# A change to a kernel

A Trainium2 kernel in raw Bass. Each change is traced through the code before it is run; then its result is given, and at the end why.

## The inputs

From the reference program:

~~~python
kernel_name = 'mk_macaron_d1_jaxref_r8_aa5e2f'
~~~

The reference program's inputs, by name, type and shape:

~~~text
L0_attn_u: float32 [8, 1024, 128]
L0_attn_pre_norm_w: float32 [128]
L0_attn_in_proj_w: float32 [384, 128]
L0_attn_short_w: float32 [384, 1, 3]
L0_attn_short_b: float32 [384]
L0_attn_log_poles: float32 [128, 16, 1]
L0_attn_residues: float32 [128, 16]
L0_attn_D_skip: float32 [128]
L0_attn_out_proj_w: float32 [128, 128]
L0_attn_post_norm_w: float32 [128]
L0_attn_l1_w: float32 [336, 128]
L0_attn_l2_w: float32 [336, 128]
L0_attn_l3_w: float32 [128, 336]
L0_ffn_W1: float32 [512, 128]
L0_ffn_b1: float32 [512]
L0_ffn_W2: float32 [128, 512]
L0_ffn_b2: float32 [128]
~~~

## The kernel

This version passes the check below. Parts that the changes do not touch are left out, as marked.

~~~python
from contextlib import ExitStack
import concourse.bass as bass
from concourse import mybir
F32 = mybir.dt.float32
F16 = mybir.dt.float16
BF16 = mybir.dt.bfloat16
ALU = mybir.AluOpType
ACT = mybir.ActivationFunctionType
AX_X = mybir.AxisListType.X
P = 128
B, L, D = 8, 1024, 128
FF = 512
NF = FF // P
S = 16
K = 3
GF = 336
GP = 112
NG = GF // GP
TILES = B * L // P
CH = L // P
T4 = 4
BT = T4 * P
NB = TILES // T4
DG = P // S
NGR = D // DG
TAB = NGR * P
HW = 2 * P
LN_EPS = 1e-5
RMS_EPS = 1e-6
MIX_C = 2 * D
def after(eng, sem, count):
    if not (isinstance(count, int) and count <= 0):
        eng.wait_ge(sem, count)
def each_block(eng, step, peel_front, peel_back=2):
    for i in range(peel_front):
        step(i, i % 2, i)
    with eng.Fori(peel_front // 2, (NB - peel_back) // 2) as pair:
        step(pair * 2, 0, None)
        step(pair * 2 + 1, 1, None)
    for i in range(NB - peel_back, NB):
        step(i, i % 2, i)
def macaron_kernel(nc, x, w1t, b1c, w2t, bias_rows, pre_w, wint, short_rows, short_bc, poles, residues,
                   dskip, wot, post_w, l12t, l3t, out):
    with ExitStack() as ctx:
        def sb(name, shape, dt):
            return ctx.enter_context(nc.sbuf_tensor(name, shape, dt))
        def sem(name):
            return ctx.enter_context(nc.semaphore(name))
        xres = sb("xres", [P, TILES, D], F32)
        xv = sb("xv", [P, D, TILES], F32)
        x2T = sb("x2T", [P, B * L], F32)
        ring = sb("toeplitz_ring", [P, 4, DG, P], F32)
# ... lines 53 to 56 left out
        ones_b = sb("ones_b", [P, P], BF16)
        w1 = sb("w1", [P, FF], F16)
        w2 = sb("w2", [P, NF, D], F16)
        b1 = sb("b1", [P, NF], F32)
        brow = sb("brow", [P, MIX_C + D], BF16)
        wk_hi = sb("wk_hi", [P, K, 3 * D], F16)
        wk_lo = sb("wk_lo", [P, K, 3 * D], F16)
# ... lines 64 to 84 left out
        xn = sb("xn", [P, 2, T4, P], F32)
        xnT_hi = sb("xnT_hi", [P, 2, BT], F16)
        xnT_lo = sb("xnT_lo", [P, 2, BT], F16)
        h32 = sb("h32", [P, 2, BT], F32)
        h_hi = sb("h_hi", [P, 2, NF, BT], F16)
        h_lo = sb("h_lo", [P, 2, NF, BT], F16)
        bnst = sb("bnst", [P, 2, T4, 6], F32)
# ... lines 92 to 97 left out
        mv2 = sb("mv2", [P, 2, 6, T4], F32)
        ms = sb("ms", [P, 2, 7, T4], F32)
        vt = sb("vt", [P, 2, 2, P], F32)
        qs = sb("qs", [P, 2, P], F32)
        vs = sb("vs", [P, 2, P], F32)
        ssum = sb("ssum", [P, 2, TILES], F32)
        dk = sb("dk", [P, 2, TILES], F32)
        state = sb("state", [P, 2, TILES], F32)
        ss = sb("ss", [P, 2, T4], F32)
        rr = sb("rr", [P, 2, 3, T4], F32)
# ... lines 108 to 117 left out
        q_all, v_all = vq[:, 0:TAB], vq[:, TAB:2 * TAB]
        gm = h_hi[:, :, :, :].rearrange("p a b c -> p (a b c)").bitcast(F32).rearrange(
            "p (a d t) -> p a d t", a=4, d=DG)[:, 0:2]
# ... lines 121 to 125 left out
        y_sb = vq[:, 2 * BT:4 * BT].rearrange("p (a t d) -> p a t d", a=2, t=T4)
        g1 = vq[0:GP, 4 * BT:6 * BT].rearrange("p (a t) -> p a t", a=2)
        yst, zm, zT_hi, zT_lo = xin, xn, xnT_hi, xnT_lo
        bank = [ctx.enter_context(nc.psum_tensor(f"bank{n}", [P, BT], F32)) for n in range(8)]
        ps_xnT, ps_up, ps_down, ps_inT = bank[0], bank[1:3], bank[3], bank[4]
        ps_mix, ps_x2 = bank[5:7], bank[7]
        ps_state, ps_conv = bank[0:2], bank[2:4]
        ps_yT, ps_proj, ps_l1, ps_zT, ps_l2, ps_l3 = bank[0], bank[1], bank[2:4], bank[4], bank[5:7], bank[7]
        hpad = nc.dram_tensor("impulse", [D, HW], F32, kind="Internal")
        ffn_w_loaded, mix_w_loaded, x_loaded = sem("ffn_w_loaded"), sem("mix_w_loaded"), sem("x_loaded")
        impulse_stored, out_stored = sem("impulse_stored"), sem("out_stored")
        toeplitz_loaded = [sem(f"toeplitz_loaded{s}") for s in range(4)]
        cleared = sem("cleared")
# ... lines 139 to 143 left out
        ternary_ready = sem("ternary_ready")
# ... lines 145 to 147 left out
        ffn_T, ffn_hi, ffn_lo, up_done, gelu_done, hid_lo, down_done, resid_done = (
            sem("ffn_T"), sem("ffn_hi"), sem("ffn_lo"), sem("up_done"), sem("gelu_done"), sem("hid_lo"),
            sem("down_done"), sem("resid_done"))
        mix_bn, mix_stats, mix_step, mix_normed, mix_T, mix_hi, mix_lo = (
            sem("mix_bn"), sem("mix_stats"), sem("mix_step"), sem("mix_normed"), sem("mix_T"), sem("mix_hi"),
            sem("mix_lo"))
        mix_mm, v_copied, xv_done, x2_mm, x2_stored = (
            sem("mix_mm"), sem("v_copied"), sem("xv_done"), sem("x2_mm"), sem("x2_stored"))
        tab_ready, state_mm, masked_done, summed, decay_ready, scanned, carry_ready, conv_mm, y_stored = (
            sem("tab_ready"), sem("state_mm"), sem("masked_done"), sem("summed"), sem("decay_ready"),
            sem("scanned"), sem("carry_ready"), sem("conv_mm"), sem("y_stored"))
        y_staged, y_T, gated, proj_mm, u_centred, u_ready, y_sum, squared = (
            sem("y_staged"), sem("y_T"), sem("gated"), sem("proj_mm"), sem("u_centred"), sem("u_ready"),
            sem("y_sum"), sem("squared"))
        z_var, z_rstd, z_ready, xy_done, z_T, z_hi, z_lo = (
            sem("z_var"), sem("z_rstd"), sem("z_ready"), sem("xy_done"), sem("z_T"), sem("z_hi"), sem("z_lo"))
        l12_mm, g1_done, glu_done, l3_mm, mixed = (
            sem("l12_mm"), sem("g1_done"), sem("glu_done"), sem("l3_mm"), sem("mixed"))
        block = ctx.enter_context(nc.Block())
        def tiles_of(t, i):
            return t[:, bass.ds(i * T4, T4), :]
        def per_tile(stat):
            return stat.unsqueeze(2).to_broadcast([P, T4, D])
        @block.sync
        def _(sp):
            sp.dma_start(tiles_of(xres, 0), x[:, 0:T4, :]).then_inc(x_loaded, 16)
            for dst, src in ((w1s, w1t), (w2s, w2t), (b1[:], b1c)):
                sp.dma_start(dst, src).then_inc(ffn_w_loaded, 16)
            for dst, src in ((brs, bias_rows), (prew[:], pre_w), (wins, wint), (srows, short_rows),
                             (sbx2[:], short_bc), (lp[:], poles), (res[:], residues), (dsk[:], dskip),
                             (wo[:], wot), (postw[:], post_w), (l12s, l12t), (l3[:], l3t)):
                sp.dma_start(dst, src).then_inc(mix_w_loaded, 16)
            with sp.Fori(1, NB) as i:
                sp.wait_ge(x_loaded, i * 16)
                sp.dma_start(tiles_of(xres, i), x[:, bass.ds(i * T4, T4), :]).then_inc(x_loaded, 16)
            sp.wait_ge(impulse_ready, 1)
            sp.dma_start(hpad.ap().rearrange("(g p) w -> p g w", p=DG), hp).then_inc(impulse_stored, 16)
            sp.wait_ge(impulse_stored, 16)
            for g in range(NGR):
                after(sp, conv_mm, g - 3)
                src = bass.AP(hpad, g * DG * HW, [[1, P], [HW, DG], [1, P]])
                sp.dma_start(ring[:, g % 4, :, :], src).then_inc(toeplitz_loaded[g % 4], 16)
            with sp.Fori(0, NB) as i:
                sp.wait_ge(resid_done, i + (NB + 1))
                sp.dma_start(out[:, bass.ds(i * T4, T4), :], tiles_of(xres, i)).then_inc(out_stored, 16)
            sp.wait_ge(out_stored, 16 * NB)
        @block.tensor
        def _(pe):
# ... lines 196 to 212 left out
            def ffn_transpose(n, par):
                pe.wait_ge(ffn_normed, n + 1)
                after(pe, ffn_lo, n)
                for t in range(T4):
                    last = pe.transpose(ps_xnT[:, t * P:(t + 1) * P], xn[:, par, t, :], ident[:])
                last.then_inc(ffn_T, 1)
            def ffn_up(n, par, f):
                if f == 0:
                    pe.wait_ge(ffn_lo, n + 1)
                after(pe, gelu_done, n * NF + f - 1)
                o = ps_up[f % 2][:]
                pe.matmul(o, w1[:, f * P:(f + 1) * P], xnT_hi[:, par, :], start=True, stop=False)
                pe.matmul(o, w1[:, f * P:(f + 1) * P], xnT_lo[:, par, :], start=False, stop=True)\
                    .then_inc(up_done, 1)
            def ffn_down(n, par):
                pe.wait_ge(hid_lo, n * NF + NF)
                after(pe, resid_done, n)
                for t in range(T4):
                    o = ps_down[:, t * P:(t + 1) * P]
                    pe.matmul(o, ones_b[:], brow[:, MIX_C:MIX_C + D], start=True, stop=False)
                    for f in range(NF):
                        cut = slice(t * P, (t + 1) * P)
                        pe.matmul(o, h_hi[:, par, f, cut], w2[:, f, :], start=False, stop=False)
                        last = pe.matmul(o, h_lo[:, par, f, cut], w2[:, f, :], start=False, stop=f == NF - 1)
                last.then_inc(down_done, 1)
            def mix_transpose(i, par):
                pe.wait_ge(mix_normed, i + 1)
                after(pe, mix_lo, i)
                for t in range(T4):
                    last = pe.transpose(ps_inT[:, t * P:(t + 1) * P], xin[:, par, t, :], ident[:])
                last.then_inc(mix_T, 1)
            def mix_project(j, par, pair):
                if pair == 0:
                    pe.wait_ge(mix_lo, j + 1)
                after(pe, xv_done, j * 2 + (pair - 1))
                for a in range(2):
                    o = ps_mix[pair][:, a * MIX_C:(a + 1) * MIX_C]
                    pe.matmul(o, ones_b[:], brow[:, 0:MIX_C], start=True, stop=False)
                    for k in range(K):
                        at = par * BT + (2 * pair + a) * P + k
                        hi, lo = xinT_hi[:, at:at + P], xinT_lo[:, at:at + P]
                        pe.matmul(o, hi, wk_hi[:, k, D:3 * D], start=False, stop=False)
                        pe.matmul(o, hi, wk_lo[:, k, D:3 * D], start=False, stop=False)
                        last = pe.matmul(o, lo, wk_hi[:, k, D:3 * D], start=False, stop=k == K - 1)
                last.then_inc(mix_mm, 1)
            def mix_project_x2(j, par):
                after(pe, x2_stored, j)
                for k in range(K):
                    at = par * BT + k
                    pe.matmul(ps_x2[:], wk_hi[:, k, 0:D], xinT_hi[:, at:at + BT], start=k == 0, stop=False)
                    pe.matmul(ps_x2[:], wk_hi[:, k, 0:D], xinT_lo[:, at:at + BT], start=False, stop=False)
                    last = pe.matmul(ps_x2[:], wk_lo[:, k, 0:D], xinT_hi[:, at:at + BT], start=False,
                                     stop=k == K - 1)
                last.then_inc(x2_mm, 1)
            ffn_transpose(0, 0)
            def step(i, par, known):
                ffn_up(i, par, 0)
                ffn_up(i, par, 1)
                if known != NB - 1:
                    ffn_transpose(i + 1, 1 - par)
                if known is None or known >= 2:
                    mix_project(i - 2, par, 0)
                ffn_up(i, par, 2)
                if known is None or known >= 2:
                    mix_project(i - 2, par, 1)
                ffn_up(i, par, 3)
                if known is None or known >= 2:
                    mix_project_x2(i - 2, par)
                ffn_down(i, par)
                if known != 0:
                    mix_transpose(i - 1, 1 - par)
            each_block(pe, step, 4)
            mix_transpose(NB - 1, 1)
            for j in (NB - 2, NB - 1):
                mix_project(j, j % 2, 0)
                mix_project(j, j % 2, 1)
                mix_project_x2(j, j % 2)
            pe.wait_ge(xv_done, 2 * NB)
            pe.wait_ge(resid_done, NB)
            def group_rhs(g):
                return xv[:, bass.ds(g * DG, DG), :].rearrange("p a b -> p (a b)")
            def conv_state(g, s):
                pe.wait_ge(tab_ready, g + 1)
                after(pe, masked_done, g - 1)
                pe.matmul(ps_state[s % 2][:], vs[:, s % 2, :], group_rhs(g), start=True, stop=True)\
                    .then_inc(state_mm, 1)
            def conv_out(g, s, turn):
                pe.wait_ge(carry_ready, g + 1)
                after(pe, y_stored, g - 1)
                o = ps_conv[s % 2]
                pe.matmul(o[:], qs[:, s % 2, :], gm[:, s % 2, :, :].rearrange("p d t -> p (d t)"),
                          start=True, stop=True, skip_group_check=True)
                pe.wait_ge(toeplitz_loaded[s], turn * 16 + 16)
                for c in range(DG):
                    last = pe.matmul(o[:, c * TILES:(c + 1) * TILES], ring[:, s, c, :],
                                     xv[:, bass.ds(g * DG + c, 1), :].rearrange("p a b -> p (a b)"),
                                     start=False, stop=True, skip_group_check=True)
                last.then_inc(conv_mm, 1)
            conv_state(0, 0)
            for s in range(4):
                conv_state(s + 1, (s + 1) % 4)
                conv_out(s, s, 0)
            with pe.Fori(1, NGR // 4 - 1) as turn:
                for s in range(4):
                    conv_state(turn * 4 + (s + 1), (s + 1) % 4)
                    conv_out(turn * 4 + s, s, turn)
            for s in range(4):
                g = NGR - 4 + s
                if g + 1 < NGR:
                    conv_state(g + 1, (s + 1) % 4)
                conv_out(g, s, NGR // 4 - 1)
            def y_transpose(i, par):
                pe.wait_ge(y_staged, i + 1)
                after(pe, gated, i)
                for t in range(T4):
                    last = pe.transpose(ps_yT[:, t * P:(t + 1) * P], yst[:, par, t, :], flip[:])
                last.then_inc(y_T, 1)
            def project_out(i, par):
                pe.wait_ge(gated, i + 1)
                after(pe, y_sum, i)
                for t in range(T4):
                    last = pe.matmul(ps_proj[:, t * P:(t + 1) * P], yxT[:, par, t * P:(t + 1) * P], wo[:],
                                     start=True, stop=True)
                last.then_inc(proj_mm, 1)
            def z_transpose(i, par):
                pe.wait_ge(z_ready, i + 1)
                after(pe, z_lo, i)
                for t in range(T4):
                    last = pe.transpose(ps_zT[:, t * P:(t + 1) * P], zm[:, par, t, :], ident[:])
                last.then_inc(z_T, 1)
            def gate_up(i, par, f):
                if f == 0:
                    pe.wait_ge(z_lo, i + 1)
                b = (NG * par + f) % 2
                after(pe, glu_done, i * NG + (f - 1))
                for m, ps in ((f, ps_l1[b]), (NG + f, ps_l2[b])):
                    o = ps[0:GP, :]
                    pe.matmul(o, l12_hi[:, m, :], zT_hi[:, par, :], start=True, stop=False)
                    pe.matmul(o, l12_hi[:, m, :], zT_lo[:, par, :], start=False, stop=False)
                    last = pe.matmul(o, l12_lo[:, m, :], zT_hi[:, par, :], start=False, stop=True)
                last.then_inc(l12_mm, 1)
            def gate_down(i, par):
                pe.wait_ge(glu_done, i * NG + NG)
                after(pe, mixed, i)
                for t in range(T4):
                    for f in range(NG):
                        last = pe.matmul(ps_l3[:, t * P:(t + 1) * P], gg[:, par, f, t * P:(t + 1) * P],
                                         l3[:, f, :], start=f == 0, stop=f == NG - 1)
                last.then_inc(l3_mm, 1)
            pe.wait_ge(masked_done, NGR)
            pe.wait_ge(y_stored, NGR)
# ... lines 364 to 367 left out
            def step(i, par, known):
                gate_up(i, par, 0)
                if known is None or known < NB - 2:
                    y_transpose(i + 2, par)
                gate_up(i, par, 1)
                if known != 0:
                    gate_down(i - 1, 1 - par)
                if known is None or known < NB - 2:
                    project_out(i + 2, par)
                gate_up(i, par, 2)
                if known != NB - 1:
                    z_transpose(i + 1, 1 - par)
            each_block(pe, step, 2)
            gate_down(NB - 1, 1)
            pe.wait_ge(gated, NB)
            pe.wait_ge(y_sum, NB)
            pe.wait_ge(glu_done, NG * NB)
            ffn_transpose(NB, 0)
            def step(i, par, known):
                ffn_up(i + NB, par, 0)
                ffn_up(i + NB, par, 1)
                if known != 0:
                    ffn_down(i + (NB - 1), 1 - par)
                if known != NB - 1:
                    ffn_transpose(i + (NB + 1), 1 - par)
                ffn_up(i + NB, par, 2)
                ffn_up(i + NB, par, 3)
            each_block(pe, step, 2)
            ffn_down(2 * NB - 1, 1)
        @block.scalar
        def _(act):
            act.wait_ge(ffn_w_loaded, 48)
# ... lines 400 to 404 left out
            for q in range(4):
                act.wait_ge(pow_T, q + 1)
                act.activation(v_all[:, q * BT:(q + 1) * BT], bank[4 + q][:], ACT.Copy).then_inc(tables_ready, 1)
            def ffn_split_hi(n, par):
                act.wait_ge(ffn_T, n + 1)
                act.activation(xnT_hi[:, par, :], ps_xnT[:], ACT.Copy).then_inc(ffn_hi, 1)
            def ffn_gelu(n, par, f):
                act.wait_ge(up_done, n * NF + f + 1)
                after(act, hid_lo, n * NF + f - 1)
                act.activation(h32[:, f % 2, :], ps_up[f % 2][:], ACT.Gelu, bias=b1[:, f:f + 1])
                act.activation(h_hi[:, par, f, :], ps_up[f % 2][:], ACT.Gelu, bias=b1[:, f:f + 1])\
                    .then_inc(gelu_done, 1)
            def mix_split_hi(i, par):
                act.wait_ge(mix_T, i + 1)
                act.activation(xinT_hi[:, 2 + par * BT:2 + (par + 1) * BT], ps_inT[:], ACT.Copy)\
                    .then_inc(mix_hi, 1)
            def copy_v(j, pair):
                act.wait_ge(mix_mm, j * 2 + (pair + 1))
                after(act, xv_done, j * 2 + (pair - 1))
                act.activation(vt[:, pair, :, :], ps_mix[pair][:].rearrange("p (a c) -> p a c", a=2)[:, :, D:2 * D],
                               ACT.Copy).then_inc(v_copied, 1)
            def store_x2(j):
                act.wait_ge(x2_mm, j + 1)
                act.activation(x2T[:, bass.ds(j * BT, BT)], ps_x2[:], ACT.Identity, bias=sbx2[:, 0:1])\
                    .then_inc(x2_stored, 1)
            ffn_split_hi(0, 0)
            def step(i, par, known):
                ffn_gelu(i, par, 0)
                ffn_gelu(i, par, 1)
                if known != NB - 1:
                    ffn_split_hi(i + 1, 1 - par)
                if known is None or known >= 2:
                    copy_v(i - 2, 0)
                ffn_gelu(i, par, 2)
                if known is None or known >= 2:
                    copy_v(i - 2, 1)
                ffn_gelu(i, par, 3)
                if known is None or known >= 2:
                    store_x2(i - 2)
                if known != 0:
                    mix_split_hi(i - 1, 1 - par)
            each_block(act, step, 4)
            mix_split_hi(NB - 1, 1)
            for j in (NB - 2, NB - 1):
                copy_v(j, 0)
                copy_v(j, 1)
                store_x2(j)
            def store_y(g, s):
                act.wait_ge(conv_mm, g + 1)
                act.activation(xv[:, bass.ds(g * DG, DG), :],
                               ps_conv[s % 2][:].rearrange("p (c t) -> p c t", c=DG), ACT.Copy).then_inc(y_stored, 1)
            with act.Fori(0, NGR // 2) as turn:
                for s in range(2):
                    store_y(turn * 2 + s, s)
            def square(i, par):
                act.wait_ge(y_sum, i + 1)
                after(act, z_T, i - 1)
                for t in range(T4):
                    last = act.activation(zm[:, par, t, :], y_sb[:, par, t, :], ACT.Square,
                                          accum_out=ss[:, par, t:t + 1])
                last.then_inc(squared, 1)
            def z_split_hi(i, par):
                act.wait_ge(z_T, i + 1)
                act.activation(zT_hi[:, par, :], ps_zT[:], ACT.Copy).then_inc(z_hi, 1)
            def gate_gelu(i, par, f):
                b = (NG * par + f) % 2
                act.wait_ge(l12_mm, i * NG + (f + 1))
                after(act, glu_done, i * NG + (f - 1))
                act.activation(g1[:, b, :], ps_l1[b][0:GP, :], ACT.Gelu_apprx_tanh).then_inc(g1_done, 1)
# ... lines 474 to 476 left out
            def step(i, par, known):
                gate_gelu(i, par, 0)
                gate_gelu(i, par, 1)
                if known is None or known < NB - 2:
                    square(i + 2, par)
                gate_gelu(i, par, 2)
                if known != NB - 1:
                    z_split_hi(i + 1, 1 - par)
            each_block(act, step, 2)
            ffn_split_hi(NB, 0)
            def step(i, par, known):
                ffn_gelu(i + NB, par, 0)
                ffn_gelu(i + NB, par, 1)
                if known != NB - 1:
                    ffn_split_hi(i + (NB + 1), 1 - par)
                ffn_gelu(i + NB, par, 2)
                ffn_gelu(i + NB, par, 3)
            each_block(act, step, 2)
        @block.vector
        def _(dve):
            chain = [0]
            def link(ins):
                chain[0] += 1
                ins.then_inc(dve_step, 1)
                dve.wait_ge(dve_step, chain[0])
# ... lines 502 to 562 left out
            def stats(n, par, buf, agg, sems, tile_block):
# ... lines 564 to 578 left out
                dve.scalar_tensor_tensor(m[:, 1, :], m[:, 4, :], 1.0 / D, m[:, 5, :], ALU.mult, ALU.add)\
                    .then_inc(out_sem, 1)
            def ffn_stat(n, i, par):
                after(dve, ffn_normed, n - 1)
                stats(n, par, bnst, mv, (ffn_bn, ffn_square, ffn_stats), i)
            def ffn_split_lo(n, par):
                dve.wait_ge(ffn_hi, n + 1)
                dve.tensor_tensor(xnT_lo[:, par, :], ps_xnT[:], xnT_hi[:, par, :], ALU.subtract).then_inc(ffn_lo, 1)
            def hidden_lo(n, par, f):
                dve.wait_ge(gelu_done, n * NF + f + 1)
                dve.tensor_tensor(h_lo[:, par, f, :], h32[:, f % 2, :], h_hi[:, par, f, :], ALU.subtract)\
                    .then_inc(hid_lo, 1)
            def ffn_residual(n, i):
                dve.wait_ge(down_done, n + 1)
                xb = tiles_of(xres, i).rearrange("p t d -> p (t d)")
                dve.scalar_tensor_tensor(xb, ps_down[:], 0.5, xb, ALU.mult, ALU.add).then_inc(resid_done, 1)
            def mix_stat(i, par):
                stats(i, par, bnst2, mv2, (mix_bn, mix_square, mix_stats), i)
            def mix_split_lo(i, par):
                dve.wait_ge(mix_hi, i + 1)
                cut = slice(2 + par * BT, 2 + (par + 1) * BT)
                dve.tensor_tensor(xinT_lo[:, cut], ps_inT[:], xinT_hi[:, cut], ALU.subtract).then_inc(mix_lo, 1)
            def gate_x1_v(j, pair):
                dve.wait_ge(v_copied, j * 2 + (pair + 1))
                dve.tensor_tensor(xv[:, :, bass.ds(j * T4 + 2 * pair, 2)],
                                  ps_mix[pair][:].rearrange("p (a c) -> p c a", a=2)[:, 0:D, :],
                                  vt[:, pair, :, :].rearrange("p a c -> p c a"), ALU.mult).then_inc(xv_done, 1)
# ... lines 606 to 609 left out
            def step(i, par, known):
                if known is None or known < NB - 2:
                    dve.wait_ge(x_loaded, i * 16 + 48)
                    ffn_stat(i + 2, i + 2, par)
                hidden_lo(i, par, 0)
                hidden_lo(i, par, 1)
                if known != NB - 1:
                    ffn_split_lo(i + 1, 1 - par)
                if known is None or known >= 2:
                    gate_x1_v(i - 2, 0)
                hidden_lo(i, par, 2)
                if known is None or known >= 2:
                    gate_x1_v(i - 2, 1)
                hidden_lo(i, par, 3)
                ffn_residual(i, i)
                dve.wait_ge(resid_done, i + 1)
                after(dve, mix_normed, i - 1)
                if known != 0:
                    mix_split_lo(i - 1, 1 - par)
                mix_stat(i, par)
            each_block(dve, step, 4)
            mix_split_lo(NB - 1, 1)
            for j in (NB - 2, NB - 1):
                gate_x1_v(j, 0)
                gate_x1_v(j, 1)
            mask_cols = sel[:].unsqueeze(2).to_broadcast([P, DG, TILES])
            dve.wait_ge(hid_lo, NF * NB)
            dve.wait_ge(down_done, NB)
            dve.memset(gm, 0.0).then_inc(dve_step, 1)
            chain[0] += 1
            dve.wait_ge(dve_step, chain[0])
# ... lines 641 to 666 left out
            def stage_y(i, par):
                after(dve, y_T, i - 1)
                dve.tensor_copy(yst[:, par, :, :], xv[:, :, bass.ds(i * T4, T4)].rearrange("p d t -> p t d"))\
                    .then_inc(y_staged, 1)
            def gate_y(i, par):
                dve.wait_ge(y_T, i + 1)
                after(dve, proj_mm, i - 1)
                dve.tensor_tensor(yxT[:, par, :], ps_yT[:], x2T[:, bass.ds(i * BT, BT)], ALU.mult)\
                    .then_inc(gated, 1)
            def sum_y(i, par):
                dve.wait_ge(proj_mm, i + 1)
                dve.wait_ge(u_ready, i + 1)
                after(dve, xy_done, i - 1)
                dve.tensor_tensor(y_sb[:, par, :, :], ps_proj[:].rearrange("p (t d) -> p t d", t=T4),
                                  u_sb[:, par, :, :], ALU.add).then_inc(y_sum, 1)
            def z_split_lo(i, par):
                dve.wait_ge(z_hi, i + 1)
                dve.tensor_tensor(zT_lo[:, par, :], ps_zT[:], zT_hi[:, par, :], ALU.subtract).then_inc(z_lo, 1)
            def glu(i, par, f):
                b = (NG * par + f) % 2
                dve.wait_ge(g1_done, i * NG + (f + 1))
                if f == 0:
                    after(dve, l3_mm, i - 1)
                dve.tensor_tensor(gg[:, par, f, :], ps_l2[b][0:GP, :], g1[:, b, :], ALU.mult).then_inc(glu_done, 1)
            def mixer_residual(i):
                dve.wait_ge(l3_mm, i + 1)
                dve.wait_ge(xy_done, i + 1)
                xb = tiles_of(xres, i).rearrange("p t d -> p (t d)")
                dve.tensor_tensor(xb, ps_l3[:], xb, ALU.add).then_inc(mixed, 1)
            dve.wait_ge(y_stored, NGR)
            stage_y(0, 0)
# ... lines 698 to 701 left out
            stage_y(2, 0)
            z_split_lo(0, 0)
            def step(i, par, known):
                if known is None or known < NB - 3:
                    stage_y(i + 3, 1 - par)
                glu(i, par, 0)
                if known is None or known < NB - 2:
                    gate_y(i + 2, par)
                glu(i, par, 1)
                if known != 0:
                    mixer_residual(i - 1)
                if known is None or known < NB - 2:
                    sum_y(i + 2, par)
                glu(i, par, 2)
                if known != NB - 1:
                    z_split_lo(i + 1, 1 - par)
            each_block(dve, step, 2, 4)
            mixer_residual(NB - 1)
            dve.wait_ge(mixed, NB)
            ffn_stat(NB, 0, 0)
            ffn_stat(NB + 1, 1, 1)
            ffn_split_lo(NB, 0)
            def step(i, par, known):
                if known is None or known < NB - 2:
                    ffn_stat(i + (NB + 2), i + 2, par)
                hidden_lo(i + NB, par, 0)
                hidden_lo(i + NB, par, 1)
                if known != 0:
                    ffn_residual(i + (NB - 1), i - 1)
                if known != NB - 1:
                    ffn_split_lo(i + (NB + 1), 1 - par)
                hidden_lo(i + NB, par, 2)
                hidden_lo(i + NB, par, 3)
            each_block(dve, step, 2)
            ffn_residual(2 * NB - 1, NB - 1)
        @block.gpsimd
        def _(pool):
            pool.memset(mhalf[:], -0.5)
            pool.memset(ln_eps[:], LN_EPS)
            pool.memset(rms_eps[:], RMS_EPS)
            pool.memset(inv_d[:], 1.0 / D)
            pool.memset(sel[:], 1.0)
            pool.memset(flip[:], 0.0)
            pool.memset(ident[:], 0.0).then_inc(cleared, 1)
            pool.wait_ge(cleared, 1)
            pool.affine_select(ident[:], ident[:], pattern=[[-1, P]], compare_op=ALU.not_equal, fill=1.0,
                               base=0, channel_multiplier=1)
            pool.affine_select(flip[:], flip[:], pattern=[[1, P]], compare_op=ALU.not_equal, fill=1.0,
# ... lines 750 to 754 left out
            pool.affine_select(sel[:], sel[:], pattern=[[S, DG]], compare_op=ALU.is_ge, fill=0.0,
                               base=S - 1, channel_multiplier=-1).then_inc(sel_ready, 1)
            def ffn_norm(n, i, par):
                pool.wait_ge(ffn_stats, n + 1)
                pool.tensor_tensor(fs[:, par, 0, :], mv[:, par, 1, :], ln_eps[:], ALU.add).then_inc(ffn_var, 1)
                pool.wait_ge(ffn_var, n + 1)
                after(pool, ffn_T, n - 1)
                pool.tensor_tensor(fs[:, par, 1, :], fs[:, par, 0, :], mhalf[:], ALU.pow)
                pool.tensor_tensor(xn[:, par, :, :], tiles_of(xres, i), per_tile(mv[:, par, 0, :]), ALU.add)\
                    .then_inc(ffn_centred, 1)
                pool.wait_ge(ffn_centred, n + 1)
                pool.tensor_tensor(xn[:, par, :, :], xn[:, par, :, :], per_tile(fs[:, par, 1, :]), ALU.mult)\
                    .then_inc(ffn_normed, 1)
            steps = 6
            def mix_norm(i, par):
# ... lines 770 to 780 left out
                pool.wait_ge(mix_step, i * steps + 4)
                pool.tensor_tensor(m[:, 4, :], m[:, 3, :], rms_eps[:], ALU.add).then_inc(mix_step, 1)
                pool.wait_ge(mix_step, i * steps + 5)
                pool.tensor_tensor(m[:, 5, :], m[:, 4, :], mhalf[:], ALU.pow)
# ... lines 785 to 789 left out
                pool.wait_ge(mix_scale, i + 1)
                pool.tensor_tensor(xin[:, par, :, :], xin[:, par, :, :], per_tile(m[:, 6, :]), ALU.mult)\
                    .then_inc(mix_normed, 1)
            pool.wait_ge(weights_ready, 1)
            ffn_norm(0, 0, 0)
            ffn_norm(1, 1, 1)
            def step(i, par, known):
                if known is None or known < NB - 2:
                    ffn_norm(i + 2, i + 2, par)
                mix_norm(i, par)
            each_block(pool, step, 2)
            def stage_tables(g, s):
                after(pool, conv_mm, g - 1)
                pool.tensor_copy(vs[:, s % 2, :], v_all[:, bass.ds(g * P, P)])
                pool.tensor_copy(qs[:, s % 2, :], q_all[:, bass.ds(g * P, P)]).then_inc(tab_ready, 1)
            for g in range(2):
                stage_tables(g, g)
            with pool.Fori(1, NGR // 2) as turn:
                for s in range(2):
                    stage_tables(turn * 2 + s, s)
            def make_u(i, par):
                cols = bass.ds(i * T4, T4)
                after(pool, y_sum, i - 1)
                pool.tensor_tensor(u_sb[:, par, :, :], tiles_of(xres, i), per_tile(negm1[:, cols]), ALU.add)\
                    .then_inc(u_centred, 1)
                pool.wait_ge(u_centred, i + 1)
                pool.tensor_tensor(u_sb[:, par, :, :], u_sb[:, par, :, :], per_tile(rstd1[:, cols]), ALU.mult)\
                    .then_inc(u_ready, 1)
            def z_norm(i, par):
                pool.wait_ge(squared, i + 1)
                pool.tensor_tensor(rr[:, par, 0, :], ss[:, par, :], inv_d[:], ALU.mult).then_inc(z_var, 1)
                pool.wait_ge(z_var, i * 2 + 1)
                pool.tensor_tensor(rr[:, par, 1, :], rr[:, par, 0, :], rms_eps[:], ALU.add).then_inc(z_var, 1)
                pool.wait_ge(z_var, i * 2 + 2)
                pool.tensor_tensor(rr[:, par, 2, :], rr[:, par, 1, :], mhalf[:], ALU.pow).then_inc(z_rstd, 1)
                pool.wait_ge(z_rstd, i + 1)
                pool.tensor_tensor(zm[:, par, :, :], y_sb[:, par, :, :], per_tile(rr[:, par, 2, :]), ALU.mult)\
                    .then_inc(z_ready, 1)
                pool.tensor_tensor(tiles_of(xres, i), tiles_of(xres, i), y_sb[:, par, :, :], ALU.add)\
                    .then_inc(xy_done, 1)
# ... lines 830 to 835 left out
            def step(i, par, known):
                if known is None or known < NB - 2:
                    z_norm(i + 2, par)
                if known is None or known < NB - 3:
                    make_u(i + 3, 1 - par)
            each_block(pool, step, 2, 4)
            pool.wait_ge(z_T, NB)
            ffn_norm(NB, 0, 0)
            ffn_norm(NB + 1, 1, 1)
            def step(i, par, known):
                if known is None or known < NB - 2:
                    ffn_norm(i + (NB + 2), i + 2, par)
            each_block(pool, step, 2)
def kernel(**inputs):
# ... lines 850 to 852 left out
    def arr(name):
        return np.asarray(inputs["L0_" + name])
    def rows(a):
        return np.broadcast_to(a.reshape(1, -1), (P, a.size))
# ... lines 857 to 879 left out
    for name, a in data.items():
        arrays[name] = np.ascontiguousarray(a)
        args.append(nc.dram_tensor(name, a.shape, F32, kind="ExternalInput").ap())
    args.append(nc.dram_tensor("out", (P, TILES, D), F32, kind="ExternalOutput").ap())
# ... lines 884 to 888 left out
~~~

## The check

Each version is built for the chip and then run in the instruction-level simulator with its race detector on. The run must end, and the outputs must be finite and agree with the reference within bounds. A version can fail by a data race, a semaphore race, a deadlock, NaN or inf, wrong values, a read of memory that it has not written, or a refusal by the build. The simulator fills memory that was never written with NaN and refuses most reads of bytes that still belong to an earlier tile.

## Change 1, to the kernel above

~~~diff
--- before.py
+++ after.py
@@ -57,6 +57,7 @@
         ones_b = sb("ones_b", [P, P], BF16)
         w1 = sb("w1", [P, FF], F16)
         w2 = sb("w2", [P, NF, D], F16)
+        w2_last = sb("w2_last", [P, D], F32)
         b1 = sb("b1", [P, NF], F32)
         brow = sb("brow", [P, MIX_C + D], BF16)
         wk_hi = sb("wk_hi", [P, K, 3 * D], F16)
@@ -85,7 +86,7 @@
         xn = sb("xn", [P, 2, T4, P], F32)
         xnT_hi = sb("xnT_hi", [P, 2, BT], F16)
         xnT_lo = sb("xnT_lo", [P, 2, BT], F16)
-        h32 = sb("h32", [P, 2, BT], F32)
+        h32 = sb("h32", [P, NF, BT], F32)
         h_hi = sb("h_hi", [P, 2, NF, BT], F16)
         h_lo = sb("h_lo", [P, 2, NF, BT], F16)
         bnst = sb("bnst", [P, 2, T4, 6], F32)
@@ -98,8 +99,8 @@
         mv2 = sb("mv2", [P, 2, 6, T4], F32)
         ms = sb("ms", [P, 2, 7, T4], F32)
         vt = sb("vt", [P, 2, 2, P], F32)
-        qs = sb("qs", [P, 2, P], F32)
-        vs = sb("vs", [P, 2, P], F32)
+        qs = sb("qs", [P, 4, P], F32)
+        vs = sb("vs", [P, 4, P], F32)
         ssum = sb("ssum", [P, 2, TILES], F32)
         dk = sb("dk", [P, 2, TILES], F32)
         state = sb("state", [P, 2, TILES], F32)
@@ -126,11 +127,13 @@
         y_sb = vq[:, 2 * BT:4 * BT].rearrange("p (a t d) -> p a t d", a=2, t=T4)
         g1 = vq[0:GP, 4 * BT:6 * BT].rearrange("p (a t) -> p a t", a=2)
         yst, zm, zT_hi, zT_lo = xin, xn, xnT_hi, xnT_lo
+        h_last = x2T[:, 0:2 * BT].rearrange("p (a t) -> p a t", a=2)
         bank = [ctx.enter_context(nc.psum_tensor(f"bank{n}", [P, BT], F32)) for n in range(8)]
         ps_xnT, ps_up, ps_down, ps_inT = bank[0], bank[1:3], bank[3], bank[4]
         ps_mix, ps_x2 = bank[5:7], bank[7]
         ps_state, ps_conv = bank[0:2], bank[2:4]
         ps_yT, ps_proj, ps_l1, ps_zT, ps_l2, ps_l3 = bank[0], bank[1], bank[2:4], bank[4], bank[5:7], bank[7]
+        ps_up2 = bank[1:3] + bank[5:7]
         hpad = nc.dram_tensor("impulse", [D, HW], F32, kind="Internal")
         ffn_w_loaded, mix_w_loaded, x_loaded = sem("ffn_w_loaded"), sem("mix_w_loaded"), sem("x_loaded")
         impulse_stored, out_stored = sem("impulse_stored"), sem("out_stored")
@@ -148,6 +151,8 @@
         ffn_T, ffn_hi, ffn_lo, up_done, gelu_done, hid_lo, down_done, resid_done = (
             sem("ffn_T"), sem("ffn_hi"), sem("ffn_lo"), sem("up_done"), sem("gelu_done"), sem("hid_lo"),
             sem("down_done"), sem("resid_done"))
+        hid_lo2 = sem("hid_lo2")
+        w2_last_ready = sem("w2_last_ready")
         mix_bn, mix_stats, mix_step, mix_normed, mix_T, mix_hi, mix_lo = (
             sem("mix_bn"), sem("mix_stats"), sem("mix_step"), sem("mix_normed"), sem("mix_T"), sem("mix_hi"),
             sem("mix_lo"))
@@ -235,6 +240,29 @@
                         pe.matmul(o, h_hi[:, par, f, cut], w2[:, f, :], start=False, stop=False)
                         last = pe.matmul(o, h_lo[:, par, f, cut], w2[:, f, :], start=False, stop=f == NF - 1)
                 last.then_inc(down_done, 1)
+            def ffn2_up(n, par, f):
+                if f == 0:
+                    pe.wait_ge(ffn_lo, n + 1)
+                pe.wait_ge(gelu_done, n * NF + (f - (NF - 1)))
+                o = ps_up2[f][:]
+                pe.matmul(o, w1[:, f * P:(f + 1) * P], xnT_hi[:, par, :], start=True, stop=False)
+                pe.matmul(o, w1[:, f * P:(f + 1) * P], xnT_lo[:, par, :], start=False, stop=True)\
+                    .then_inc(up_done, 1)
+            def ffn2_down(n, i, par, half):
+                if half == 0:
+                    pe.wait_ge(hid_lo2, i * (NF - 1) + (NF - 1))
+                    pe.wait_ge(gelu_done, n * NF + NF)
+                    pe.wait_ge(resid_done, n)
+                for t in (2 * half, 2 * half + 1):
+                    o = ps_down[:, t * P:(t + 1) * P]
+                    cut = slice(t * P, (t + 1) * P)
+                    pe.matmul(o, ones_b[:], brow[:, MIX_C:MIX_C + D], start=True, stop=False)
+                    for f in range(NF - 1):
+                        pe.matmul(o, h_hi[:, par, f, cut], w2[:, f, :], start=False, stop=False)
+                        pe.matmul(o, h_lo[:, par, f, cut], w2[:, f, :], start=False, stop=False)
+                    last = pe.matmul(o, h_last[:, par, cut], w2_last[:], start=False, stop=True)
+                if half == 1:
+                    last.then_inc(down_done, 1)
             def mix_transpose(i, par):
                 pe.wait_ge(mix_normed, i + 1)
                 after(pe, mix_lo, i)
@@ -282,8 +310,9 @@
                 if known != 0:
                     mix_transpose(i - 1, 1 - par)
             each_block(pe, step, 4)
-            mix_transpose(NB - 1, 1)
             for j in (NB - 2, NB - 1):
+                if j == NB - 1:
+                    mix_transpose(j, 1)
                 mix_project(j, j % 2, 0)
                 mix_project(j, j % 2, 1)
                 mix_project_x2(j, j % 2)
@@ -294,33 +323,32 @@
             def conv_state(g, s):
                 pe.wait_ge(tab_ready, g + 1)
                 after(pe, masked_done, g - 1)
-                pe.matmul(ps_state[s % 2][:], vs[:, s % 2, :], group_rhs(g), start=True, stop=True)\
+                pe.matmul(ps_state[s % 2][:], vs[:, s, :], group_rhs(g), start=True, stop=True)\
                     .then_inc(state_mm, 1)
-            def conv_out(g, s, turn):
+            def conv_from_states(g, s):
                 pe.wait_ge(carry_ready, g + 1)
                 after(pe, y_stored, g - 1)
-                o = ps_conv[s % 2]
-                pe.matmul(o[:], qs[:, s % 2, :], gm[:, s % 2, :, :].rearrange("p d t -> p (d t)"),
+                pe.matmul(ps_conv[s % 2][:], qs[:, s, :], gm[:, s % 2, :, :].rearrange("p d t -> p (d t)"),
                           start=True, stop=True, skip_group_check=True)
+            def conv_in_chunk(g, s, turn):
                 pe.wait_ge(toeplitz_loaded[s], turn * 16 + 16)
                 for c in range(DG):
-                    last = pe.matmul(o[:, c * TILES:(c + 1) * TILES], ring[:, s, c, :],
+                    last = pe.matmul(ps_conv[s % 2][:, c * TILES:(c + 1) * TILES], ring[:, s, c, :],
                                      xv[:, bass.ds(g * DG + c, 1), :].rearrange("p a b -> p (a b)"),
                                      start=False, stop=True, skip_group_check=True)
                 last.then_inc(conv_mm, 1)
+            def conv_turn(turn, last_turn=False):
+                for s in range(4):
+                    conv_from_states(turn * 4 + s, s)
+                    if not (last_turn and s >= 2):
+                        conv_state(turn * 4 + (s + 2), (s + 2) % 4)
+                    conv_in_chunk(turn * 4 + s, s, turn)
             conv_state(0, 0)
-            for s in range(4):
-                conv_state(s + 1, (s + 1) % 4)
-                conv_out(s, s, 0)
+            conv_state(1, 1)
+            conv_turn(0)
             with pe.Fori(1, NGR // 4 - 1) as turn:
-                for s in range(4):
-                    conv_state(turn * 4 + (s + 1), (s + 1) % 4)
-                    conv_out(turn * 4 + s, s, turn)
-            for s in range(4):
-                g = NGR - 4 + s
-                if g + 1 < NGR:
-                    conv_state(g + 1, (s + 1) % 4)
-                conv_out(g, s, NGR // 4 - 1)
+                conv_turn(turn)
+            conv_turn(NGR // 4 - 1, True)
             def y_transpose(i, par):
                 pe.wait_ge(y_staged, i + 1)
                 after(pe, gated, i)
@@ -370,30 +398,34 @@
                 if known is None or known < NB - 2:
                     y_transpose(i + 2, par)
                 gate_up(i, par, 1)
+                if known is None or known < NB - 2:
+                    project_out(i + 2, par)
+                if known != NB - 1:
+                    z_transpose(i + 1, 1 - par)
+                else:
+                    ffn_transpose(NB, 0)
                 if known != 0:
                     gate_down(i - 1, 1 - par)
-                if known is None or known < NB - 2:
-                    project_out(i + 2, par)
                 gate_up(i, par, 2)
-                if known != NB - 1:
-                    z_transpose(i + 1, 1 - par)
             each_block(pe, step, 2)
-            gate_down(NB - 1, 1)
-            pe.wait_ge(gated, NB)
+            pe.wait_ge(w2_last_ready, 1)
             pe.wait_ge(y_sum, NB)
-            pe.wait_ge(glu_done, NG * NB)
-            ffn_transpose(NB, 0)
-            def step(i, par, known):
-                ffn_up(i + NB, par, 0)
-                ffn_up(i + NB, par, 1)
-                if known != 0:
-                    ffn_down(i + (NB - 1), 1 - par)
+            def step(i, par, known):
+                ffn2_up(i + NB, par, 0)
+                if known == 0:
+                    gate_down(NB - 1, 1)
+                ffn2_up(i + NB, par, 1)
                 if known != NB - 1:
                     ffn_transpose(i + (NB + 1), 1 - par)
-                ffn_up(i + NB, par, 2)
-                ffn_up(i + NB, par, 3)
+                if known != 0:
+                    ffn2_down(i + (NB - 1), i - 1, 1 - par, 0)
+                ffn2_up(i + NB, par, 2)
+                if known != 0:
+                    ffn2_down(i + (NB - 1), i - 1, 1 - par, 1)
+                ffn2_up(i + NB, par, 3)
             each_block(pe, step, 2)
-            ffn_down(2 * NB - 1, 1)
+            for half in range(2):
+                ffn2_down(2 * NB - 1, NB - 1, 1, half)
         @block.scalar
         def _(act):
             act.wait_ge(ffn_w_loaded, 48)
@@ -410,8 +442,8 @@
                 act.activation(xnT_hi[:, par, :], ps_xnT[:], ACT.Copy).then_inc(ffn_hi, 1)
             def ffn_gelu(n, par, f):
                 act.wait_ge(up_done, n * NF + f + 1)
-                after(act, hid_lo, n * NF + f - 1)
-                act.activation(h32[:, f % 2, :], ps_up[f % 2][:], ACT.Gelu, bias=b1[:, f:f + 1])
+                after(act, hid_lo, n * NF + (f - 3))
+                act.activation(h32[:, f, :], ps_up[f % 2][:], ACT.Gelu, bias=b1[:, f:f + 1])
                 act.activation(h_hi[:, par, f, :], ps_up[f % 2][:], ACT.Gelu, bias=b1[:, f:f + 1])\
                     .then_inc(gelu_done, 1)
             def mix_split_hi(i, par):
@@ -444,8 +476,9 @@
                 if known != 0:
                     mix_split_hi(i - 1, 1 - par)
             each_block(act, step, 4)
-            mix_split_hi(NB - 1, 1)
             for j in (NB - 2, NB - 1):
+                if j == NB - 1:
+                    mix_split_hi(j, 1)
                 copy_v(j, 0)
                 copy_v(j, 1)
                 store_x2(j)
@@ -477,20 +510,33 @@
             def step(i, par, known):
                 gate_gelu(i, par, 0)
                 gate_gelu(i, par, 1)
+                if known != NB - 1:
+                    z_split_hi(i + 1, 1 - par)
+                else:
+                    ffn_split_hi(NB, 0)
                 if known is None or known < NB - 2:
                     square(i + 2, par)
                 gate_gelu(i, par, 2)
-                if known != NB - 1:
-                    z_split_hi(i + 1, 1 - par)
             each_block(act, step, 2)
-            ffn_split_hi(NB, 0)
-            def step(i, par, known):
-                ffn_gelu(i + NB, par, 0)
-                ffn_gelu(i + NB, par, 1)
+            act.wait_ge(gated, NB)
+            def ffn2_gelu(n, i, par, f, known):
+                act.wait_ge(up_done, n * NF + f + 1)
+                if f == NF - 1:
+                    act.activation(h_last[:, par, :], ps_up2[f][:], ACT.Gelu, bias=b1[:, f:f + 1])\
+                        .then_inc(gelu_done, 1)
+                    return
+                if known != 0:
+                    act.wait_ge(hid_lo2, i * (NF - 1) + (f - 2))
+                act.activation(h32[:, f, :], ps_up2[f][:], ACT.Gelu, bias=b1[:, f:f + 1])
+                act.activation(h_hi[:, par, f, :], ps_up2[f][:], ACT.Gelu, bias=b1[:, f:f + 1])\
+                    .then_inc(gelu_done, 1)
+            def step(i, par, known):
+                ffn2_gelu(i + NB, i, par, 0, known)
+                ffn2_gelu(i + NB, i, par, 1, known)
                 if known != NB - 1:
                     ffn_split_hi(i + (NB + 1), 1 - par)
-                ffn_gelu(i + NB, par, 2)
-                ffn_gelu(i + NB, par, 3)
+                ffn2_gelu(i + NB, i, par, 2, known)
+                ffn2_gelu(i + NB, i, par, 3, known)
             each_block(act, step, 2)
         @block.vector
         def _(dve):
@@ -586,7 +632,7 @@
                 dve.tensor_tensor(xnT_lo[:, par, :], ps_xnT[:], xnT_hi[:, par, :], ALU.subtract).then_inc(ffn_lo, 1)
             def hidden_lo(n, par, f):
                 dve.wait_ge(gelu_done, n * NF + f + 1)
-                dve.tensor_tensor(h_lo[:, par, f, :], h32[:, f % 2, :], h_hi[:, par, f, :], ALU.subtract)\
+                dve.tensor_tensor(h_lo[:, par, f, :], h32[:, f, :], h_hi[:, par, f, :], ALU.subtract)\
                     .then_inc(hid_lo, 1)
             def ffn_residual(n, i):
                 dve.wait_ge(down_done, n + 1)
@@ -628,8 +674,9 @@
                     mix_split_lo(i - 1, 1 - par)
                 mix_stat(i, par)
             each_block(dve, step, 4)
-            mix_split_lo(NB - 1, 1)
             for j in (NB - 2, NB - 1):
+                if j == NB - 1:
+                    mix_split_lo(j, 1)
                 gate_x1_v(j, 0)
                 gate_x1_v(j, 1)
             mask_cols = sel[:].unsqueeze(2).to_broadcast([P, DG, TILES])
@@ -702,48 +749,57 @@
             stage_y(2, 0)
             z_split_lo(0, 0)
             def step(i, par, known):
+                if known in (NB - 2, NB - 1):
+                    dve.wait_ge(mixed, 2)
+                    ffn_stat(i + 2, i - (NB - 2), par)
                 if known is None or known < NB - 3:
                     stage_y(i + 3, 1 - par)
-                glu(i, par, 0)
                 if known is None or known < NB - 2:
                     gate_y(i + 2, par)
+                glu(i, par, 0)
                 glu(i, par, 1)
+                if known is None or known < NB - 2:
+                    sum_y(i + 2, par)
+                if known != NB - 1:
+                    z_split_lo(i + 1, 1 - par)
+                else:
+                    ffn_split_lo(NB, 0)
                 if known != 0:
                     mixer_residual(i - 1)
-                if known is None or known < NB - 2:
-                    sum_y(i + 2, par)
                 glu(i, par, 2)
-                if known != NB - 1:
-                    z_split_lo(i + 1, 1 - par)
             each_block(dve, step, 2, 4)
             mixer_residual(NB - 1)
-            dve.wait_ge(mixed, NB)
-            ffn_stat(NB, 0, 0)
-            ffn_stat(NB + 1, 1, 1)
-            ffn_split_lo(NB, 0)
+            def hidden_lo2(n, par, f):
+                dve.wait_ge(gelu_done, n * NF + f + 1)
+                dve.tensor_tensor(h_lo[:, par, f, :], h32[:, f, :], h_hi[:, par, f, :], ALU.subtract)\
+                    .then_inc(hid_lo2, 1)
             def step(i, par, known):
                 if known is None or known < NB - 2:
+                    dve.wait_ge(mixed, i + 3)
                     ffn_stat(i + (NB + 2), i + 2, par)
-                hidden_lo(i + NB, par, 0)
-                hidden_lo(i + NB, par, 1)
+                hidden_lo2(i + NB, par, 0)
+                if known != NB - 1:
+                    ffn_split_lo(i + (NB + 1), 1 - par)
+                hidden_lo2(i + NB, par, 1)
                 if known != 0:
                     ffn_residual(i + (NB - 1), i - 1)
-                if known != NB - 1:
-                    ffn_split_lo(i + (NB + 1), 1 - par)
-                hidden_lo(i + NB, par, 2)
-                hidden_lo(i + NB, par, 3)
+                hidden_lo2(i + NB, par, 2)
             each_block(dve, step, 2)
             ffn_residual(2 * NB - 1, NB - 1)
         @block.gpsimd
         def _(pool):
             pool.memset(mhalf[:], -0.5)
+            pool.memset(rr[:], 1.0)
+            pool.memset(ms[:], 1.0).then_inc(cleared, 1)
+            pool.wait_ge(cleared, 1)
+            pool.tensor_scalar(rr[:, 0, 0, :], rr[:, 0, 1, :], LN_EPS, -0.5, ALU.add, ALU.pow)
             pool.memset(ln_eps[:], LN_EPS)
             pool.memset(rms_eps[:], RMS_EPS)
             pool.memset(inv_d[:], 1.0 / D)
             pool.memset(sel[:], 1.0)
             pool.memset(flip[:], 0.0)
             pool.memset(ident[:], 0.0).then_inc(cleared, 1)
-            pool.wait_ge(cleared, 1)
+            pool.wait_ge(cleared, 2)
             pool.affine_select(ident[:], ident[:], pattern=[[-1, P]], compare_op=ALU.not_equal, fill=1.0,
                                base=0, channel_multiplier=1)
             pool.affine_select(flip[:], flip[:], pattern=[[1, P]], compare_op=ALU.not_equal, fill=1.0,
@@ -790,6 +846,8 @@
                 pool.wait_ge(mix_scale, i + 1)
                 pool.tensor_tensor(xin[:, par, :, :], xin[:, par, :, :], per_tile(m[:, 6, :]), ALU.mult)\
                     .then_inc(mix_normed, 1)
+            pool.wait_ge(ternary_ready, 1)
+            pool.tensor_copy(w2_last[:], w2[:, NF - 1, :]).then_inc(w2_last_ready, 1)
             pool.wait_ge(weights_ready, 1)
             ffn_norm(0, 0, 0)
             ffn_norm(1, 1, 1)
@@ -799,14 +857,14 @@
                 mix_norm(i, par)
             each_block(pool, step, 2)
             def stage_tables(g, s):
-                after(pool, conv_mm, g - 1)
-                pool.tensor_copy(vs[:, s % 2, :], v_all[:, bass.ds(g * P, P)])
-                pool.tensor_copy(qs[:, s % 2, :], q_all[:, bass.ds(g * P, P)]).then_inc(tab_ready, 1)
-            for g in range(2):
+                after(pool, conv_mm, g - 3)
+                pool.tensor_copy(vs[:, s, :], v_all[:, bass.ds(g * P, P)])
+                pool.tensor_copy(qs[:, s, :], q_all[:, bass.ds(g * P, P)]).then_inc(tab_ready, 1)
+            for g in range(4):
                 stage_tables(g, g)
-            with pool.Fori(1, NGR // 2) as turn:
-                for s in range(2):
-                    stage_tables(turn * 2 + s, s)
+            with pool.Fori(1, NGR // 4) as turn:
+                for s in range(4):
+                    stage_tables(turn * 4 + s, s)
             def make_u(i, par):
                 cols = bass.ds(i * T4, T4)
                 after(pool, y_sum, i - 1)
@@ -839,8 +897,9 @@
                 if known is None or known < NB - 3:
                     make_u(i + 3, 1 - par)
             each_block(pool, step, 2, 4)
+            pool.wait_ge(z_T, NB - 1)
+            ffn_norm(NB, 0, 0)
             pool.wait_ge(z_T, NB)
-            ffn_norm(NB, 0, 0)
             ffn_norm(NB + 1, 1, 1)
             def step(i, par, known):
                 if known is None or known < NB - 2:
~~~

### Trace

1. Inventory, in diff order.
 - `w2_last` is new, [P, D] F32, 512 bytes per partition. `h32` grows from 2 to NF=4 slots (+4096 bytes). `qs` and `vs` grow from 2 to 4 slots (+1024 bytes each).
 - `h_last` views `x2T` columns 0 to 1023. `ps_up2` is banks 1, 2, 5, 6. `hid_lo2` and `w2_last_ready` are new semaphores.
 - PE: `ffn2_up` and `ffn2_down` are new, and `mix_transpose(15)` moves behind the projections of block 14. The convolution is split, with states issued two groups ahead. The gate steps are reordered, `ffn_transpose(NB, 0)` moves into step 15, and the waits on `gated` and `glu_done` go.
 - ACT: `ffn_gelu` uses h32[f], `mix_split_hi` and `z_split_hi` move, and `ffn2_gelu` is new.
 - DVE: matching reorders, `ffn_stat(16/17)` in steps 14 and 15, and `hidden_lo2`.
 - Pool: a prelude on `rr` and `ms`, the `w2_last` copy, four-slot `stage_tables`, and an earlier `ffn_norm(NB)`.

2. Constants: TILES=64, NB=16, DG=8, NGR=16. Growth is 6656 bytes per partition. Several declarations are left out, so no total can be formed.

3. First FFN, h32. `after(act, hid_lo, n * NF + (f - 3))`: slot f was last read by hidden_lo(n-1, f), which brings hid_lo to 4(n-1)+f+1 = 4n+f-3. For n=0 the count is at most 0 and the slots have no earlier hidden_lo reader. For n=5, f=2 the wait is 19, exactly hidden_lo(4,2). h_hi[par,f] is rewritten after up_done of n, and PE issued ffn_down(n-2) before that matmul; the Trainium skill's TensorE page says matmuls complete in program order. Equal counts, so no race.

4. Does moving mix_transpose(15) disturb block 14's taps? Block 14 (par 0) reads columns 0 to BT+1. Block 15 writes from column 2+BT. Block 13, the previous par 1 user, was projected in step 15. Block 15 reads columns BT and BT+1, which are block 14's tail and still there. All three engines use the same order: the work of 14, then the split of 15, then the work of 15. mix_project(14,0) needs mix_lo 15, given by mix_split_lo(14) in step 15. No cycle.

5. Convolution tables. stage_tables(g) waits conv_mm g-3, so chunks 0 to g-4 are finished, and g-4 is the last user of slot g%4. The loop runs turns 1 to 3, g=4..15. For g=0..3 nothing is overwritten, and g=2 and 3 read the same `vq` tables as g=0 and 1; v_all was written by ACT before its first `ffn_split_hi`.

6. Convolution order on PE: state0, state1, from0, state2, chunk0, from1, state3, chunk1. State g waits masked_done g-1, so state g-2 has been read from bank g%2. state2 needs masked_done 1 and tab_ready 3; the latter needs no conv_mm. In turn 1, s=3, state 9 needs tab_ready 10, hence conv_mm 6, and seven chunks are done by then. The last turn issues states 14 and 15 only. carry_states is partly left out; masking of group g must precede its carry_ready g+1 for state g+2 to proceed, which the printed dataflow suggests.

7. Does the interleaved state clear bits of the open accumulation? `conv_from_states` opens bank 2 or 3, while `conv_state` writes bank 0 or 1. The PSUM page gives the zero region as one bank, so the chunk matmuls with start=False still add.

8. Gate loop, middle trip i=5. PE: up0, y_T(7), up1, proj(7), z_T(6), down(4), up2. DVE: stage_y(8), gate_y(7), glu0, glu1, sum_y(7), z_lo(6), resid(4), glu2. ACT: gelu0, gelu1, z_hi(6), square(7), gelu2.
 - z_T(6) needs z_ready 7, from square(6) in ACT step 4. sum_y(7) needs u_ready 8, from make_u(7) in Pool step 4. up2 needs glu_done 16, which is glu(5,0). Every wait points backwards.
 - square(7) rewrites zm[1] after z_T 6, so block 5 has been transposed.
 - zT[0] is rewritten for block 6 after z_T 7, and PE issued gate_up(4,*) before it.

9. Early ffn_norm(16). z_T 15 covers z_transpose(14), the last reader of zm[0]; block 15 uses zm[1], guarded by z_T 16. ffn_stat(16) runs in DVE step 14 behind mixed 2, so xres blocks 0 and 1 are final; step 14 starts with mixed 13. The stats internals are partly left out. PE's transpose(16) in step 15 writes bank 0, last read by gate_y(15). Is the removed `gated` wait needed? project_out(15) in PE step 13 already waits gated 16. Closed.

10. ffn_split_hi(16) writes xnT_hi[0], which aliases zT_hi[0]; ffn_T 17 follows gate_up(14,2) in PE order. gate_up(15) reads par 1, and par 1 is rewritten only after ffn_T 18, behind gate_up(15,2).

11. Removed `glu_done` wait. ffn2_up(16,0) writes bank 1, whose reader sum_y(15) is covered by `pe.wait_ge(y_sum, NB)`. Bank 2 is written only after gate_down(15), which waits glu_done 48; that also frees banks 3, 5 and 6. DVE's mixer_residual(15) waits l3_mm 16; the route to gate_down needs ffn_lo 17, issued in DVE step 15 earlier. No cycle.

12. FFN2 counts.
 - PSUM: bank f was last read by gelu(n-1,f), count 4n+f-3, the value waited for.
 - h32: hid_lo2 3i+f-2 equals 3(i-1)+f+1. For i=0 the old readers precede `gated` 16.
 - ffn2_down(n) waits hid_lo2 3i+3, gelu_done 4n+4 and resid_done n. In step 1, down(16) needs hid_lo2 3, gelu_done 68 and resid_done 16, all reachable. Residual 16 waits down_done 17, raised by half 1 after up2(17), which needs gelu_done 67.
 - The last trip, down(31), needs hid_lo2 48, that is 16*3.

13. h_last. The old x2T readers are the gate_y calls, and ACT waits gated 16 before writing. h_last[par] is rewritten after up_done 4n+4, and PE issued down(n-2) before that matmul. Both operands of the last matmul are F32, while the hi/lo products stay F16; all add in fp32 PSUM. The dropped low part of f=3 is replaced by the full fp32 value, so the sum is unchanged. The ternary weight is copied F16 to F32 exactly.

14. w2_last is read from `w2` after ternary_ready 1. The line that increments it is left out; its name and the pool's position before weights_ready fit finished ternary weights. PE waits w2_last_ready.

15. Pool prelude. The ms memset raises cleared to 1, ident's raises it to 2, and the waits match. The Pool tensor_scalar reads rr, filled with 1.0, and stays on its own partitions; (1+eps)^-0.5 is finite and z_norm overwrites it. All operands are in SBUF.

16. DVE FFN2: for i=13 it waits mixed 16, and mixer_residual(15) is issued earlier. xres block i+2 is therefore final before its stats. SP waits resid_done 17 upward, unchanged.

17. Weighing. No printed line yields a fault. The riskiest new access is bank 0 and banks 1, 2, 5, 6 at the hand-over, closed by project_out's gated 16, y_sum 16 and gate_down's glu_done 48. What remains are the left-out aliases, the total space and ternary_ready. The forecast is a pass.

Verdict before the run: it passes the check (chance of passing: 83 in 100).

### Result

The version was refused by the build.

~~~text
AssertionError: tensor_scalar on nc.gpsimd: op0=add and op1=pow must each be one of bypass, add, subtract, mult, max, min, is_equal, is_gt, is_ge, is_le, is_lt, the Pool engine's TENSOR_SCALAR op set (neuron-cc: NCC_IXCG966 "Instruction engine check failed (Pool)"; a bit-vector op pair is a Vector-engine-only form there, NCC_IBIR766). not_equal and the bit-vector ops run on nc.vector.tensor_scalar; divide, pow, mod and abs_max on neither engine's tensor_scalar
  line 943, in kernel: macaron_kernel(nc, *args)
  line 789, in macaron_kernel: @block.gpsimd
  line 795, in _: pool.tensor_scalar(rr[:, 0, 0, :], rr[:, 0, 1, :], LN_EPS, -0.5, ALU.add, ALU.pow)
~~~

## Trying a fix

The message refuses the prelude line that the change added, `pool.tensor_scalar(rr[:, 0, 0, :], rr[:, 0, 1, :], LN_EPS, -0.5, ALU.add, ALU.pow)`. Its op0 `add` is in the Pool set printed there, but its op1 `pow` is not, and the message says that `pow` is on neither engine's tensor_scalar, so a move to `dve` would not help. Step 15 weighed operands, values and partitions but not the opcode. The kernel's accepted form is `pool.tensor_tensor` with `mhalf` as exponent, as in `ffn_norm` and `z_norm`. A repair can keep this early power in that form. `mhalf` is filled before the memset that raises `cleared`; `ln_eps` is filled only later, so the add is left out: `z_norm` overwrites the result. No other printed Pool line has this slip.

~~~diff
--- before.py
+++ after.py
@@ -793,5 +793,5 @@
             pool.memset(ms[:], 1.0).then_inc(cleared, 1)
             pool.wait_ge(cleared, 1)
-            pool.tensor_scalar(rr[:, 0, 0, :], rr[:, 0, 1, :], LN_EPS, -0.5, ALU.add, ALU.pow)
+            pool.tensor_tensor(rr[:, 0, 0, :], rr[:, 0, 1, :], mhalf[:], ALU.pow)
             pool.memset(ln_eps[:], LN_EPS)
             pool.memset(rms_eps[:], RMS_EPS)
~~~

The new line has the operand shapes and opcode of the power in `z_norm`, which already builds. It reads `rr` filled with 1.0 and `mhalf` filled with -0.5, both behind the wait for `cleared` at 1, and writes a finite value that is replaced later. No count or space changes. The remaining risk is a second fault that the refusal hid: total space, left-out aliases of the enlarged buffers, or the hand-over to the second FFN. A pass is likelier. Chance of passing: 79 in 100.

The patched version passed the check.

The run confirms that `pool.tensor_tensor` with `ALU.pow` is accepted here and that the refusal hid no second fault this check finds; the patched version was not run on a chip. The patch cures the fault for the check, adds no order, and gives up the `LN_EPS` add, so the prelude now raises 1.0 itself to -0.5. No other printed place needs mending.

## Why change 1 failed

The rule that decides the case comes from the message: an op is admitted per engine and per instruction form, so a Pool `tensor_scalar` is refused if either of its two ops falls outside that form's set. Values, counts and memory play no part, as the assertion comes while the Pool block is being built. Before the change, the printed Pool powers were `tensor_tensor` instructions against a constant tile, to which the `tensor_scalar` set does not apply.

On a chip. The build refuses this version, so no program exists and nothing reaches a chip.

The trace in hindsight. Step 15 is where the trace went wrong. It checked the `cleared` counts, the fill value, the partitions and the memory, and closed with "All operands are in SBUF". It took for granted that the instruction form admits the op. Step 17 then named PSUM hand-overs as the riskiest new access and did not return to this line. Its "No printed line yields a fault" is false, since the printed prelude line is the one that the build refuses.

The printed code gave a reason to stop there. Every printed pow in the passing kernel is a `pool.tensor_tensor` against `mhalf[:]`, as in `pool.tensor_tensor(m[:, 5, :], m[:, 4, :], mhalf[:], ALU.pow)`. The printed eps additions on Pool are likewise separate tensor operations, against `ln_eps[:]` or `rms_eps[:]`. The added line was the only printed Pool `tensor_scalar`, and it fused both. That contrast suggests a limit but does not prove one; the op set itself stands in the message.

The 6656 bytes of step 2 recount correctly, and the pass of the patched version shows that the open points of step 17, the space and `ternary_ready` among them, hid no fault that this check finds.

In step 13, "so the sum is unchanged" is too strong. `h_lo` is rounded to F16, so the old high and low parts equal the fp32 value only up to rounding. This had no part in the refusal, and the patched version stayed within the check's bounds.

To carry over. When a change adds an instruction or changes its form, its engine or one of its ALU ops, check each op against that form on that engine, not just the operands' memory and ordering. On Pool, `ALU.pow` is refused in `tensor_scalar`, while the passing version uses it in `tensor_tensor`.
